# Residual add moved from VectorE into the PSUM accumulation of the back-transpose, with the statistics and normalisation reading PSUM directly

A Trainium2 kernel in raw Bass, reviewed for correctness before it was run.

## The reference

~~~python
import numpy as np
import jax
import jax.numpy as jnp
def _softmax(x, axis=-1):
    return jax.nn.softmax(x, axis=axis)
def _gelu(x):
    return jax.nn.gelu(x, approximate=True)
def _silu(x):
    return jax.nn.silu(x)
def _sigmoid(x):
    return jax.nn.sigmoid(x)
def _layernorm(x, axis=-1, eps=1e-05):
    m = jnp.mean(x, axis=axis, keepdims=True)
    v = jnp.var(x, axis=axis, keepdims=True)
    return (x - m) / jnp.sqrt(v + eps)
def _scatter_add(tgt, idx, src, axis=0):
    return tgt.at[idx].add(src)
def _segment_sum(src, seg, n):
    return jax.ops.segment_sum(src, seg, n)
kernel_name = 'mk_adj_resnorm_d1_adj_r2_46d33d'
def setup_inputs(seed: int=0):
    np.random.seed(seed)
    _w = jnp.asarray
    def _rec_inputs():
        import jax
        import jax.numpy as jnp
        _gk = jax.random.key(seed)
        x = -0.000929 + 1 * jax.random.normal(jax.random.fold_in(_gk, 1), (8192, 64), jnp.float32)
        _a = jax.random.bernoulli(jax.random.fold_in(_gk, 2), 0.000488281, (8192, 8192))
        _a = jnp.logical_or(_a, jnp.swapaxes(_a, -1, -2))
        _a = jnp.logical_or(_a, jnp.eye(8192, dtype=bool))
        _af = _a.astype(jnp.float32)
        _af = _af * jax.random.uniform(jax.random.fold_in(_gk, 3), (8192, 8192), jnp.float32, 0.05, 1)
        adj = _af
        return (x, adj)
    x, adj = _rec_inputs()
    def _L0_gnn_setup():
        import jax, jax.numpy as jnp
        import numpy as np
        P_DROP = 0.1
        key = jax.random.key(seed)
        k1, k2, k3 = jax.random.split(key, 3)
        N, D = (8192, 64)
        x = jax.random.normal(k1, (N, D), dtype=jnp.float32)
        adj = jax.random.uniform(k2, (N, N), dtype=jnp.float32)
        u = jax.random.uniform(k3, (N, D), dtype=jnp.float32)
        return {'x': x, 'adj': adj, 'u': u}
    _L0_gnn_all = _L0_gnn_setup()
    _L0_gnn_in = {k: v for k, v in _L0_gnn_all.items() if k in ('u',)}
    del _L0_gnn_all
    return {'x': x, 'adj': adj, 'L0_gnn_u': _L0_gnn_in['u']}
def reference(x, adj, L0_gnn_u):
    import jax
    import jax.numpy as jnp
    def _L0_gnn_ref(x, adj, u):
        import jax, jax.numpy as jnp
        import numpy as np
        P_DROP = 0.1
        keep = (u >= P_DROP).astype(x.dtype)
        x_drop = x * keep / (1.0 - P_DROP)
        return jnp.matmul(adj, x_drop)
    x = _layernorm(x + _L0_gnn_ref(x, adj, L0_gnn_u), axis=-1)
    return x
_drawn_inputs = setup_inputs
def setup_inputs(seed=0):
    import zlib
    import numpy as np
    out = dict(_drawn_inputs(seed))
    spreads = {}
    factors = {}
    for name, (base, spread) in spreads.items():
        noise = np.random.default_rng([zlib.crc32(name.encode()), seed]).standard_normal(out[name].shape)
        drawn = base * np.exp(spread * noise) if base else spread * noise
        out[name] = jnp.asarray(drawn.astype(out[name].dtype))
    for name, factor in factors.items():
        out[name] = (out[name] * factor).astype(out[name].dtype)
    return out
~~~

## The kernel before

This version passed the check below.

~~~python
import concourse.bass as bass
from concourse import mybir
from contextlib import ExitStack
N = 8192
D = 64
P = 128
KT = N // P
P_DROP = 0.1
EPS = 1e-5
R = 8
FULL = 7
SHORT = [4, 2, 2]
SLOT = 2048
SLOTS = 16
CHUNKS = KT * KT * P // SLOT
NC = KT * R * P // SLOT
LAST_PARTS = 8
PIECES = 4
PT = KT // PIECES
PIECE = PT * D
HALF = R * P // 2
assert FULL * R + sum(SHORT) == KT
SHORT_GROUPS = [(FULL * R + sum(SHORT[:n]), rows, FULL * NC + sum(SHORT[:n]) * NC // R)
                for n, rows in enumerate(SHORT)]
def build(nc: bass.Bass, x: bass.AP, adj: bass.AP, u: bass.AP, out: bass.AP):
    fp32 = mybir.dt.float32
    ALU = mybir.AluOpType
    ACT = mybir.ActivationFunctionType
    x_rows = x.rearrange("(p t) d -> p (t d)", p=P)
    u_rows = u.rearrange("(p t) d -> p (t d)", p=P)
    out_rows = out.rearrange("(p t) d -> p (t d)", p=P)
    with ExitStack() as ctx:
        def sb(name, shape):
            return ctx.enter_context(nc.sbuf_tensor(name, shape, fp32))
        def sem(name):
            return ctx.enter_context(nc.semaphore(name))
        adj_ring = sb("adj_ring", [P, SLOTS, SLOT])
        x_nat = sb("x_nat", [P, KT * D])
        u_nat = sb("u_nat", [P, KT * D])
        normed = u_nat
        x_drop = sb("x_drop", [P, KT * D])
        identity = sb("identity", [P, P])
        eps = sb("eps", [P, 1])
        acc_sb = sb("acc_sb", [P, HALF])
        summed = sb("summed", [P, R * D])
        stats = sb("stats", [P, R, 6])
        gap = sb("gap", [P, R])
        within = sb("within", [P, R])
        between = sb("between", [P, R])
        squares = sb("squares", [P, R])
        twice_mean = sb("twice_mean", [P, R])
        mean = sb("mean", [P, R])
        std = sb("std", [P, R])
        rstd = sb("rstd", [P, R])
        acc = ctx.enter_context(nc.psum_tensor("acc", [P, HALF], fp32))
        back = [ctx.enter_context(nc.psum_tensor(f"back{b}", [P, HALF], fp32)) for b in range(2)]
        chunk_loaded = [sem(f"chunk_loaded{s}") for s in range(SLOTS)]
        last_loaded = [sem(f"last_loaded{i}") for i in range(LAST_PARTS)]
        chunk_used = sem("chunk_used")
        x_loaded = [sem(f"x_loaded{i}") for i in range(PIECES)]
        kept_ready = sem("kept_ready")
        drop_ready = sem("drop_ready")
        zeros_ready = sem("zeros_ready")
        identity_ready = sem("identity_ready")
        acc_copied = sem("acc_copied")
        back_ready = sem("back_ready")
        sum_ready = sem("sum_ready")
        stats_ready = sem("stats_ready")
        gap_ready = sem("gap_ready")
        parts_ready = sem("parts_ready")
        between_ready = sem("between_ready")
        squares_ready = sem("squares_ready")
        eps_ready = sem("eps_ready")
        std_ready = sem("std_ready")
        rstd_ready = sem("rstd_ready")
        normed_ready = sem("normed_ready")
        out_stored = sem("out_stored")
        block = ctx.enter_context(nc.Block())
        @block.sync
        def _(sp):
            for s in range(SLOTS):
                sp.dma_start(adj_ring[:, s, :], adj[s]).then_inc(chunk_loaded[s], 16)
            with sp.Fori(1, CHUNKS // SLOTS - 1) as turn:
                for s in range(SLOTS):
                    sp.wait_ge(chunk_used, (turn - 1) * SLOTS + s + 1)
                    sp.dma_start(adj_ring[:, s, :], adj[turn * SLOTS + s]).then_inc(chunk_loaded[s], 16)
            first = CHUNKS - SLOTS
            for s in range(SLOTS - 1):
                sp.wait_ge(chunk_used, first - SLOTS + s + 1)
                sp.dma_start(adj_ring[:, s, :], adj[first + s]).then_inc(chunk_loaded[s], 16)
            sp.wait_ge(chunk_used, CHUNKS - SLOTS)
            for i in range(LAST_PARTS):
                cols = slice(i * SLOT // LAST_PARTS, (i + 1) * SLOT // LAST_PARTS)
                sp.dma_start(adj_ring[:, SLOTS - 1, cols], adj[CHUNKS - 1][:, cols]).then_inc(last_loaded[i], 16)
        @block.gpsimd
        def _(pool):
            nc.gpsimd.memset(eps[:], EPS).then_inc(eps_ready, 1)
            nc.gpsimd.memset(identity[:], 0.0).then_inc(zeros_ready, 1)
            pool.wait_ge(zeros_ready, 1)
            nc.gpsimd.affine_select(out=identity[:], in_=identity[:], compare_op=ALU.not_equal, fill=1.0,
                                    base=0, pattern=[[-1, P]], channel_multiplier=1).then_inc(identity_ready, 1)
        @block.scalar
        def _(act):
            def group(n, row, rows, chunks, parts):
                act.wait_ge(chunk_used, chunks)
                width = rows * P // 2 // parts
                for b in range(parts):
                    nc.scalar.copy(acc_sb[:, b * width:(b + 1) * width],
                                   acc[:, b * width:(b + 1) * width]).then_inc(acc_copied, 1)
                act.wait_ge(squares_ready, n + 1)
                nc.scalar.activation(std[:, 0:rows], squares[:, 0:rows], ACT.Sqrt, scale=1.0 / D,
                                     bias=eps[:]).then_inc(std_ready, 1)
                act.wait_ge(normed_ready, n + 1)
                act.dma_start(out_rows[:, bass.ds(row * D, rows * D)],
                              normed[:, bass.ds(row * D, rows * D)]).then_inc(out_stored, 16)
            for i in range(PIECES):
                cols = slice(i * PIECE, (i + 1) * PIECE)
                act.dma_start(x_nat[:, cols], x_rows[:, cols]).then_inc(x_loaded[i], 16)
                act.dma_start(u_nat[:, cols], u_rows[:, cols]).then_inc(x_loaded[i], 16)
            act.wait_ge(eps_ready, 1)
            with act.Fori(0, FULL) as g:
                group(g, g * R, R, (g + 1) * NC, 2)
            for n, (row, rows, chunk) in enumerate(SHORT_GROUPS):
                group(FULL + n, row, rows, chunk + rows * NC // R, 1)
            act.wait_ge(out_stored, 16 * (FULL + len(SHORT)))
        @block.tensor
        def _(pe):
            def product(rows, slot, tt, t):
                width = rows * P // 2
                for h in range(2):
                    at = tt * 2 * width + h * width
                    last = nc.tensor.matmul(acc[h * D:(h + 1) * D, 0:width], x_drop[:, t * D:(t + 1) * D],
                                            adj_ring[:, slot, at:at + width],
                                            start=(t == 0), stop=(t == KT - 1))
                return last
            def turn_back(rows, parts, done):
                for b in range(parts):
                    pe.wait_ge(acc_copied, done + b + 1)
                    for c in range(rows // 2 // parts):
                        at = (b * (rows // 2 // parts) + c) * P
                        last = nc.tensor.transpose(back[b][:, c * P:(c + 1) * P], acc_sb[:, at:at + P], identity[:])
                    last.then_inc(back_ready, 1)
            pe.wait_ge(identity_ready, 1)
            with pe.Fori(0, FULL) as g:
                tiles = SLOT // (R * P)
                for k in range(NC):
                    if k * tiles % PT == 0:
                        pe.wait_ge(drop_ready, k * tiles // PT + 1)
                    pe.wait_ge(chunk_loaded[k % SLOTS], (g * (NC // SLOTS) + k // SLOTS + 1) * 16)
                    for tt in range(tiles):
                        last = product(R, k % SLOTS, tt, k * tiles + tt)
                    last.then_inc(chunk_used, 1)
                turn_back(R, 2, g * 2)
            for n, (row, rows, chunk) in enumerate(SHORT_GROUPS):
                tiles = SLOT // (rows * P)
                for k in range(KT // tiles):
                    slot = (chunk + k) % SLOTS
                    final = chunk + k == CHUNKS - 1
                    if not final:
                        pe.wait_ge(chunk_loaded[slot], ((chunk + k) // SLOTS + 1) * 16)
                    for tt in range(tiles):
                        if final and tt * LAST_PARTS % tiles == 0:
                            pe.wait_ge(last_loaded[tt * LAST_PARTS // tiles], 16)
                        last = product(rows, slot, tt, k * tiles + tt)
                    last.then_inc(chunk_used, 1)
                turn_back(rows, 1, 2 * FULL + n)
        @block.vector
        def _(dve):
            def group(n, row, rows, parts, done):
                width = rows * D // parts
                for b in range(parts):
                    dve.wait_ge(back_ready, done + b + 1)
                    nc.vector.tensor_tensor(summed[:, b * width:(b + 1) * width], back[b][:, 0:width],
                                            x_nat[:, bass.ds(row * D + b * width, width)],
                                            ALU.add).then_inc(sum_ready, 1)
                for r in range(rows):
                    if r % (rows // parts) == 0:
                        dve.wait_ge(sum_ready, done + r * parts // rows + 1)
                    last = nc.vector.bn_stats(stats[:, r, :], summed[:, r * D:(r + 1) * D])
                last.then_inc(stats_ready, 1)
                m0, q0, m1, q1 = (stats[:, 0:rows, i] for i in (1, 2, 4, 5))
                dve.wait_ge(stats_ready, n + 1)
                nc.vector.tensor_tensor(gap[:, 0:rows], m0, m1, ALU.subtract).then_inc(gap_ready, 1)
                nc.vector.tensor_tensor(within[:, 0:rows], q0, q1, ALU.add)
                nc.vector.tensor_tensor(twice_mean[:, 0:rows], m0, m1, ALU.add).then_inc(parts_ready, 1)
                dve.wait_ge(gap_ready, n + 1)
                nc.vector.scalar_tensor_tensor(out=between[:, 0:rows], in0=gap[:, 0:rows], scalar=D / 4,
                                               in1=gap[:, 0:rows], op0=ALU.mult, op1=ALU.mult
                                               ).then_inc(between_ready, 1)
                dve.wait_ge(parts_ready, n + 1)
                nc.vector.tensor_scalar(mean[:, 0:rows], twice_mean[:, 0:rows], 0.5, None, ALU.mult)
                dve.wait_ge(between_ready, n + 1)
                nc.vector.tensor_tensor(squares[:, 0:rows], within[:, 0:rows], between[:, 0:rows],
                                        ALU.add).then_inc(squares_ready, 1)
                dve.wait_ge(std_ready, n + 1)
                nc.vector.reciprocal(rstd[:, 0:rows], std[:, 0:rows]).then_inc(rstd_ready, 1)
                dve.wait_ge(rstd_ready, n + 1)
                for r in range(rows):
                    last = nc.vector.tensor_scalar(normed[:, bass.ds((row + r) * D, D)], summed[:, r * D:(r + 1) * D],
                                                   mean[:, r:r + 1], rstd[:, r:r + 1],
                                                   ALU.subtract, ALU.mult)
                last.then_inc(normed_ready, 1)
                dve.wait_ge(normed_ready, n + 1)
            for i in range(PIECES):
                cols = slice(i * PIECE, (i + 1) * PIECE)
                dve.wait_ge(x_loaded[i], 32)
                nc.vector.scalar_tensor_tensor(out=x_drop[:, cols], in0=u_nat[:, cols], scalar=P_DROP,
                                               in1=x_nat[:, cols], op0=ALU.is_ge, op1=ALU.mult
                                               ).then_inc(kept_ready, 1)
                dve.wait_ge(kept_ready, i + 1)
                nc.vector.tensor_scalar(x_drop[:, cols], x_drop[:, cols], 1.0 / (1.0 - P_DROP), None,
                                        ALU.mult).then_inc(drop_ready, 1)
            with dve.Fori(0, FULL) as g:
                group(g, g * R, R, 2, g * 2)
            for n, (row, rows, _) in enumerate(SHORT_GROUPS):
                group(FULL + n, row, rows, 1, 2 * FULL + n)
def kernel(x, adj, L0_gnn_u):
    import numpy as np
    import concourse.bacc as bacc
    from concourse.bass_utils import run_bass_kernel_spmd
    x, adj, u = np.asarray(x), np.asarray(adj), np.asarray(L0_gnn_u)
    chunks = np.empty((CHUNKS, P, SLOT), adj.dtype)
    by_row = adj.reshape(P, KT, N)
    groups = [(g * R, R, g * NC) for g in range(FULL)] + SHORT_GROUPS
    for row, rows, first in groups:
        tiles = SLOT // (rows * P)
        n = KT // tiles
        part = by_row[:, row:row + rows].reshape(P, rows // 2, 2, P, n, tiles).transpose(4, 3, 5, 2, 1, 0)
        chunks[first:first + n].reshape(n, P, tiles, 2, rows // 2, P)[...] = part
    arrays = {"x": x, "adj_chunks": chunks, "u": u}
    nc = bacc.Bacc("TRN2", target_bir_lowering=False, num_devices=1)
    args = [nc.dram_tensor(name, a.shape, mybir.dt.from_np(a.dtype), kind="ExternalInput").ap()
            for name, a in arrays.items()]
    out = nc.dram_tensor("out", (N, D), mybir.dt.float32, kind="ExternalOutput").ap()
    build(nc, *args, out)
    r = run_bass_kernel_spmd(nc, [arrays], core_ids=[0])
    return r.results[0]["out"]
~~~

## The change

The change drops the `summed` buffer and the VectorE add that formed x + adj @ x_drop. TensorE now seeds each `back` bank with the x rows through an identity matmul that opens an accumulation group. It then accumulates the transposed products on top by multiplying each `acc_sb` block with `identity`. VectorE runs `bn_stats` and the final `tensor_scalar` straight from `back`, which saves a pass per group and the `sum_ready` handshake.

~~~diff
--- before.py
+++ after.py
@@ -41,9 +41,8 @@
         x_drop = sb("x_drop", [P, KT * D])
         identity = sb("identity", [P, P])
         eps = sb("eps", [P, 1])
         acc_sb = sb("acc_sb", [P, HALF])
-        summed = sb("summed", [P, R * D])
         stats = sb("stats", [P, R, 6])
         gap = sb("gap", [P, R])
         within = sb("within", [P, R])
         between = sb("between", [P, R])
@@ -63,9 +62,8 @@
         zeros_ready = sem("zeros_ready")
         identity_ready = sem("identity_ready")
         acc_copied = sem("acc_copied")
         back_ready = sem("back_ready")
-        sum_ready = sem("sum_ready")
         stats_ready = sem("stats_ready")
         gap_ready = sem("gap_ready")
         parts_ready = sem("parts_ready")
         between_ready = sem("between_ready")
@@ -132,14 +130,19 @@
                     last = nc.tensor.matmul(acc[h * D:(h + 1) * D, 0:width], x_drop[:, t * D:(t + 1) * D],
                                             adj_ring[:, slot, at:at + width],
                                             start=(t == 0), stop=(t == KT - 1))
                 return last
-            def turn_back(rows, parts, done):
+            def finish(row, rows, parts, done):
+                width = rows * D // parts
                 for b in range(parts):
                     pe.wait_ge(acc_copied, done + b + 1)
-                    for c in range(rows // 2 // parts):
-                        at = (b * (rows // 2 // parts) + c) * P
-                        last = nc.tensor.transpose(back[b][:, c * P:(c + 1) * P], acc_sb[:, at:at + P], identity[:])
+                    nc.tensor.matmul(back[b][:, 0:width], identity[:],
+                                     x_nat[:, bass.ds(row * D + b * width, width)], start=True, stop=False)
+                    blocks = rows // 2 // parts
+                    for c in range(blocks):
+                        at = (b * blocks + c) * P
+                        last = nc.tensor.matmul(back[b][:, c * P:(c + 1) * P], acc_sb[:, at:at + P], identity[:],
+                                                start=False, stop=(c == blocks - 1))
                     last.then_inc(back_ready, 1)
             pe.wait_ge(identity_ready, 1)
             with pe.Fori(0, FULL) as g:
                 tiles = SLOT // (R * P)
@@ -149,9 +152,9 @@
                     pe.wait_ge(chunk_loaded[k % SLOTS], (g * (NC // SLOTS) + k // SLOTS + 1) * 16)
                     for tt in range(tiles):
                         last = product(R, k % SLOTS, tt, k * tiles + tt)
                     last.then_inc(chunk_used, 1)
-                turn_back(R, 2, g * 2)
+                finish(g * R, R, 2, g * 2)
             for n, (row, rows, chunk) in enumerate(SHORT_GROUPS):
                 tiles = SLOT // (rows * P)
                 for k in range(KT // tiles):
                     slot = (chunk + k) % SLOTS
@@ -162,22 +165,19 @@
                         if final and tt * LAST_PARTS % tiles == 0:
                             pe.wait_ge(last_loaded[tt * LAST_PARTS // tiles], 16)
                         last = product(rows, slot, tt, k * tiles + tt)
                     last.then_inc(chunk_used, 1)
-                turn_back(rows, 1, 2 * FULL + n)
+                finish(row, rows, 1, 2 * FULL + n)
         @block.vector
         def _(dve):
             def group(n, row, rows, parts, done):
-                width = rows * D // parts
-                for b in range(parts):
-                    dve.wait_ge(back_ready, done + b + 1)
-                    nc.vector.tensor_tensor(summed[:, b * width:(b + 1) * width], back[b][:, 0:width],
-                                            x_nat[:, bass.ds(row * D + b * width, width)],
-                                            ALU.add).then_inc(sum_ready, 1)
+                def sums(r):
+                    b, at = r * parts // rows, r % (rows // parts) * D
+                    return back[b][:, at:at + D]
                 for r in range(rows):
                     if r % (rows // parts) == 0:
-                        dve.wait_ge(sum_ready, done + r * parts // rows + 1)
-                    last = nc.vector.bn_stats(stats[:, r, :], summed[:, r * D:(r + 1) * D])
+                        dve.wait_ge(back_ready, done + r * parts // rows + 1)
+                    last = nc.vector.bn_stats(stats[:, r, :], sums(r))
                 last.then_inc(stats_ready, 1)
                 m0, q0, m1, q1 = (stats[:, 0:rows, i] for i in (1, 2, 4, 5))
                 dve.wait_ge(stats_ready, n + 1)
                 nc.vector.tensor_tensor(gap[:, 0:rows], m0, m1, ALU.subtract).then_inc(gap_ready, 1)
@@ -195,9 +195,9 @@
                 dve.wait_ge(std_ready, n + 1)
                 nc.vector.reciprocal(rstd[:, 0:rows], std[:, 0:rows]).then_inc(rstd_ready, 1)
                 dve.wait_ge(rstd_ready, n + 1)
                 for r in range(rows):
-                    last = nc.vector.tensor_scalar(normed[:, bass.ds((row + r) * D, D)], summed[:, r * D:(r + 1) * D],
+                    last = nc.vector.tensor_scalar(normed[:, bass.ds((row + r) * D, D)], sums(r),
                                                    mean[:, r:r + 1], rstd[:, r:r + 1],
                                                    ALU.subtract, ALU.mult)
                 last.then_inc(normed_ready, 1)
                 dve.wait_ge(normed_ready, n + 1)
~~~

## The check

The check is the build for the chip, then a run in the instruction-level simulator with its race detector on. The run must end, and the outputs must be finite and agree with the reference within bounds. The ways it can end:

A. it passes
B. a data race: two accesses to the same memory (SBUF, PSUM or DRAM) that nothing orders, a PSUM bank conflict among them
C. a semaphore race: a wait that different increments can meet, or an increment or clear that is not ordered with a wait and can change what the wait sees
D. deadlock or hang: instructions wait on each other for ever, whether the build finds the cycle, the simulator stops, or the run times out
E. NaN or inf turns up in an output or on the way
F. wrong values: finite, but they differ from the reference by more than the check allows
G. a read of memory that was never written or still holds another tile's data, or an access out of bounds
H. the build refuses the kernel: no space, an operand or instruction that the hardware rules do not allow, or a check of the builder such as low-precision accumulation
I. the chip stops the program with an error

## The review, before the run

**`back` reuse (highest risk).** `back[b]` used to be free after the add. It now stays live until the last normalising `tensor_scalar`, so PE must not open the next group's accumulation before then.
- `finish` places the seed after `pe.wait_ge(acc_copied, done + b + 1)`.
- ACT makes those copies for group g only after leaving group g-1 through `act.wait_ge(normed_ready, n + 1)`.
- `normed_ready` is incremented by the last `tensor_scalar` that reads `sums(r)`, and VectorE is in order.
- The chain is therefore: VectorE reads of g-1, `normed_ready`, ACT copy, `acc_copied`, seed of g. It also holds from group 6 into the short groups, which reuse `back[0]`.

**Bank conflicts.** `acc`, `back[0]` and `back[1]` are each 512 fp32, one full bank. While VectorE reads `back[0]`, PE writes `back[1]` or `acc`. While ACT copies the second half of `acc`, PE writes only `back[0]`. Next-group products start after `finish` has waited for both copies. No two engines share a bank unordered.

**Accumulation bits.** The seed covers columns 0:256 on 128 partitions (rows 8 with parts 2, or rows 4 with parts 1), or 0:128 (rows 2). The blocks then cover exactly 0:128 and 128:256, or 0:128 alone, with `start=False`. Every column was just written, so each block adds. The Trainium skill's PSUM page recommends this seeding through an identity matmul. No second `start` falls in the bank while the group is open.

`stop` is set only on the last block, so columns 0:128 of a two-block group never see it. By the same page the stop flag has no effect on the data, and the group closes within one bank. A builder or simulator that tracked groups by exact address pattern could object. This is the first doubtful place.

**`x_nat` read by PE.** There is no direct wait on `x_loaded`. In the first group PE waits for `drop_ready` 1, 2, 3, 4 at k = 0, 8, 16, 24. Each increment follows `dve.wait_ge(x_loaded[i], 32)`, so all pieces have landed before the first `finish`. Nothing writes `x_nat` later; only `u_nat` is aliased as `normed`.

**Counts.**
- `acc_copied` and `back_ready` rise by 2 per full group and 1 per short group, reaching 14 + 3 = 17.
- PE waits for g*2+1 and g*2+2, then 15, 16, 17.
- VectorE waits at r = 0 and r = 4 for `done + r * parts // rows + 1`, giving the same values.
- `sum_ready` has no remaining waiter.

**Layout.** Host packing puts output row 2c+h at `acc[h*64+d, c*128+p]`. Block c's product with `identity` yields `back[p, c*128 + h*64 + d]`. The seed puts x at `row*D + (2c+h)*64 + d` in the same column. `sums(r)` gives b = 0 for r 0 to 3 and b = 1 for r 4 to 7, at 0, 64, 128, 192.

**Uninitialised reads.** A real matmul would spread NaN through 0 × NaN, unlike a pure move. `acc_sb` is written on all 128 partitions over the columns read, `identity` is complete before `identity_ready`, and `back[:, 256:512]` is never read.

**Operands.**
- `bn_stats` and `tensor_scalar` each take one PSUM tensor; `mean` and `rstd` are SBUF pointer scalars.
- All operands are fp32, and each matmul output in `finish` is at most 256 columns.
- The seed's moving operand has a register-held offset, `bass.ds(row * D + b * width, width)`. This is new on PE, though VectorE and the DMAs already used such slices. Its maximum end is 6·512 + 512 = 3584, below 4096.

**VectorE ordering.** `stats_ready`, `parts_ready`, `between_ready` and `rstd_ready` are unchanged. `stats` is rewritten only after the closing `normed_ready` wait.

**Numerics.** The products with 0 and 1 and the fp32 addition in PSUM replace an fp32 add. Any difference is at rounding level.

The least trusted place is the seed matmul in `finish`: its register-offset operand and a group whose members cover different column ranges.

A 87%, B 4%, C 1%, D 1%, E 1%, F 2%, G 1%, H 3%, I 0%

Forecast: A.

## The result

The version passed the check.

## Which parts matter

Each of these was run through the same check:

- the change without its part at lines 67 to 67 (from `sum_ready = sem("sum_ready")`) of the kernel before: passed the check

## Why

The riskiest consequence of the change is that `back` now lives longer. Before, VectorE added `back[b]` into `summed` and the bank was done. Now `bn_stats` reads it and, after the square root and reciprocal, `tensor_scalar` reads it again through `sums(r)`.

The order that protects the bank was already there:
- VectorE attaches `last.then_inc(normed_ready, 1)` to the last read.
- ACT runs `act.wait_ge(normed_ready, n + 1)` before it leaves a group.
- Only afterwards does ACT copy `acc` for the next group and raise `acc_copied`.
- PE runs `pe.wait_ge(acc_copied, done + b + 1)` before its seed.

The same chain covers `acc_sb`, whose PE readers finish before `back_ready`, which VectorE waits on. Had ACT's `normed_ready` wait sat after the next group's copies, PE could have overwritten `back` while VectorE was still normalising from it. That variant was not run.

The sum itself rests on the accumulation flags. The seed has `start=True, stop=False` and covers `0:width`. The blocks have `start=False` and cover the same columns in pieces of 128: two blocks for 256 columns, or one block for 128. Every block therefore adds to an x value already placed by a matmul. With `start=True` on the blocks, each would on a chip overwrite its own columns and x would vanish from the result (not run). The pass shows that build and simulator accept a group whose seed is wider than its blocks and whose stop flag comes only on the last block.

The layout holds because seed and blocks agree on columns. `acc` row h*64+d, column c*128+p holds output row 2c+h of partition p. The block product with `identity` puts it at column c*128+h*64+d of partition p. That is (2c+h)*64+d, where the seed placed x. `sums(r)` reads the same index, with r 0 to 3 in `back[0]` and r 4 to 7 in `back[1]` for eight rows.

`x_nat` gained a reader on PE with no wait of its own on `x_loaded`. The order is indirect. With 2 tiles per chunk and `PT` = 16, PE waits for `drop_ready` 1, 2, 3, 4 at k = 0, 8, 16, 24. VectorE raises each only after `dve.wait_ge(x_loaded[i], 32)`. All four pieces have landed before the first `finish`. Seeding before those waits could have read x too early (not run).

The counts match: `acc_copied` and `back_ready` both reach 2·7 + 3 = 17. VectorE's waits on `back_ready` follow the same `done` values that `sum_ready` used.

The one partial run kept the declaration `sum_ready = sem("sum_ready")` and also passed. No line of the new kernel increments or waits on that semaphore, so removing it is only tidying. That run says nothing about the seed, the flags or the lifetime of `back`. The explanation of those rests on reading the code, and the passing run agrees with it. How large the numerical difference from the old VectorE add is, and whether the kernel became faster, is not settled by anything shown.

## On a chip

The Trainium skill's page on PSUM supports the identity-matmul seed on trn2, where a matmul without the start flag adds wherever the bit is set, so the accumulation should carry over. Nothing shown settles how exactly the chip's fp32 matmul reproduces x and the accumulated products when they pass through `identity`, nor the timing. No chip run is shown.

## The review in hindsight

The forecast was right. The deciding step was the chain for the longer-lived bank: "VectorE reads of g-1, `normed_ready`, ACT copy, `acc_copied`, seed of g". It closed the most likely race with lines that the change leaves untouched. The second useful step found the missing direct wait on `x_loaded` and closed it through `drop_ready` with the actual k values.

The place named as least trusted, the seed's register-held offset and its mixed column ranges, turned out to be accepted by the build and the simulator.

Two checks were thinner than the rest. The reuse of `acc_sb` between ACT and PE was not traced, although the same chain covers it. The bound of 3584 is right for the register-held offset it was given for, which is the loop's; the last short group, with a constant offset, ends at 62·64 + 128 = 4096, exactly the end of `x_nat`, and was not worked out. Neither affects the result.

## What to carry to other kernels

When a change removes a staging copy and lets later steps read PSUM directly, find the new last reader of the bank and trace from it to the next write, including the step from the loop into any tail code. When a value is seeded into PSUM, put it there with a matmul that has the start flag, give the following matmuls no start flag, and check that they stay within the seeded columns and partitions and that no other matmul with the start flag writes to that bank and those quadrants while the group is open. When an engine gains a new input, look for the wait that covers it, and if the wait is indirect, count that every piece is covered before the first read.
